# A change to a kernel

A Trainium2 kernel in raw Bass. Each change is traced through the code before it is run; then its result is given, and at the end why.

## The inputs

The reference program's inputs, by name, type and shape:

~~~text
x: float32 [1, 1024, 128]
ctx_1024: float32 [1, 6404, 128]
g_xattn: float32 [1]
g_ffn: float32 [1]
L0_xattn_Wq: float32 [128, 128]
L0_xattn_Wkv: float32 [16, 128]
L0_xattn_Wc: float32 [128, 128]
L0_ffn_rW1: float32 [128, 512]
L0_ffn_rb1: float32 [512]
L0_ffn_rW2: float32 [512, 512]
L0_ffn_rb2: float32 [512]
L0_ffn_rW3: float32 [512, 8]
L0_ffn_rb3: float32 [8]
L0_ffn_eW1: float32 [8, 128, 512]
L0_ffn_eb1: float32 [8, 512]
L0_ffn_eW2: float32 [8, 512, 128]
L0_ffn_eb2: float32 [8, 128]
~~~

## The kernel

This version passes the check below. Parts that the changes do not touch are left out, as marked.

~~~python
from contextlib import ExitStack
import concourse.bass as bass
from concourse import mybir
F32 = mybir.dt.float32
F32R = mybir.dt.float32r
BF16 = mybir.dt.bfloat16
U32 = mybir.dt.uint32
ALU = mybir.AluOpType
ACT = mybir.ActivationFunctionType
AX = mybir.AxisListType
P = 128
D = 128
TOK = 1024
NT = TOK // P
M = 6404
PAIRS = M // 2
NKV = -(-PAIRS // P)
TAIL = PAIRS - (NKV - 1) * P
H, DH = 16, 8
HALF = 512
NL = TOK // HALF
SCALE = 1.0 / (DH ** 0.5)
EPS = 1e-5
HID = 4 * D
KH = HID // P
E, TOPK = 8, 2
CAP = int(TOK / E * 1.25)
SLOTS = E * CAP
NS = SLOTS // P
NG, GH = 4, 4
RS = 32
W = 256
NQ = TOK // W
TQ = W // P
HB = HALF // W
NCH = 8
CH_ENDS = [2 * -(-PAIRS * (c + 1) // (2 * NCH)) for c in range(NCH)]
CHUNKS = [(0 if c == 0 else CH_ENDS[c - 1], CH_ENDS[c]) for c in range(NCH)]
CHUNK = max(e - b for b, e in CHUNKS)
MID = CHUNKS[NCH // 2][0]
NKG = -(-PAIRS // HALF)
LOWEST = -3.0e38
SEARCHED = NT - 2
STEP = CHUNKS[1][1] - CHUNKS[1][0]
LEAD = 5
FAR = 16384.0
def program(nc, x, ctx_mem, g_xattn, g_ffn, Wq, Wkv, Wc, rW1, rb1, rW2, rb2, rW3, rb3, eW1, eb1, eW2, eb2, out):
# ... lines 48 to 51 left out
    with ExitStack() as stack:
        def sb(name, shape, dt=F32):
            return stack.enter_context(nc.sbuf_tensor(name, shape, dt))
        def sem(name):
            return stack.enter_context(nc.semaphore(name))
        ps = stack.enter_context(nc.psum_tensor("ps", [P, 8 * HALF], F32))
        def bank(b, n=1):
            return ps[:, b * HALF:(b + n) * HALF]
        ident = sb("ident", [P, P])
# ... lines 61 to 64 left out
        C_WQ, C_WC, C_WKV, C_B, C_ROW = 0, 128, 256, 272, 320
# ... lines 66 to 85 left out
        def sba(name, shape, dt=F32):
            return attention.enter_context(nc.sbuf_tensor(name, shape, dt))
# ... lines 88 to 97 left out
        kd_blk = sba("kd_blk", [P, GH, HALF], F32R)
        q_rows = sba("q_rows", [P, NG, TOK], F32R)
        with ExitStack() as early:
            gain = early.enter_context(nc.sbuf_tensor("gain", [P, 3, CHUNK], F32))
            q_nat = early.enter_context(nc.sbuf_tensor("q_nat", [P, NT, D], F32))
            sel_hi = early.enter_context(nc.sbuf_tensor("sel_hi", [P, H, RS], F32R))
            sel_lo = early.enter_context(nc.sbuf_tensor("sel_lo", [P, H, RS], F32R))
            pick_p = early.enter_context(nc.sbuf_tensor("pick_p", [P, NT, P], BF16))
        k_blk = sba("k_blk", [P, GH, TOK], F32R)
        q_hi = sba("q_hi", [P, TOK], F32R)
        q_lo = sba("q_lo", [P, TOK], F32R)
# ... lines 109 to 117 left out
        at = sba("at", [P, 2], U32)
# ... lines 119 to 140 left out
        idx_b = sba("idx_b", [P, 2, NT], BF16)
        row_c = sba("row_c", [P, 3, NT])
        pad = sba("pad", [P, NT])
        row_s = sba("row_s", [P, NT])
        row_f = sba("row_f", [P, NT])
        row_u = sba("row_u", [P, NT], U32)
        uses = sba("uses", [P, NT])
        weight_v = sba("weight_v", [P, NT])
        k_a = sba("k_a", [P, 2, P], F32R)
        rr = sba("rr", [P, 1])
        ge = sba("ge", [P, 8])
        k_low = sba("k_low", [P, 1])
        k_sgn = sba("k_sgn", [P, 1])
        k_one = sba("k_one", [P, 1])
        v_ext = sba("v_ext", [P, NT, RS])
        mx = sba("mx", [P, NT, H])
        nm_hi = shared[0:H, 0:TOK]
        nm_lo = shared[0:H, TOK:2 * TOK]
        kd_a = shared[:, 2 * TOK:2 * TOK + HALF]
        chosen = kd_blk[:].bitcast(F32)[:, 0:2, 0:CHUNK]
        m_rows = [nc.dram_tensor(f"m_rows{i}", [P * NCH, CHUNK], F32) for i in range(SEARCHED)]
# ... lines 162 to 178 left out
        with ExitStack() as hidden:
            h1 = hidden.enter_context(nc.sbuf_tensor("h1", [P, KH, TOK], F32))
            h2 = hidden.enter_context(nc.sbuf_tensor("h2", [P, KH, TOK], F32))
# ... lines 182 to 225 left out
        fin = sb("fin", [P, NT, D])
        s_x = [sem(f"x_loaded{half}") for half in range(NL)]; s_kv = [sem(f"kv_loaded{j}") for j in range(6)]
        s_small = sem("small_loaded"); s_wql = sem("wq_loaded"); s_w = sem("weights_loaded")
        s_const = sem("pool_consts");
        s_cT = sem("consts_transposed"); s_cs = sem("consts_copied")
        s_ve = sem("variance_ready"); s_rstd = sem("rstd_ready"); s_xn = sem("xn_ready")
        s_xT = sem("xn_transposed"); s_xTs = sem("xnT_copied"); s_qp = sem("q_projected")
        s_qhi = sem("q_hi_ready"); s_qlo = sem("q_lo_ready")
        s_kvT = sem("kv_transposed"); s_khi = sem("kvt_hi_ready"); s_klo = sem("kvt_lo_ready")
        s_sc = sem("scores_ready"); s_scd = sem("score_gains_product"); s_rl = sem("gains_ready"); s_qn = sem("q_nat_ready"); s_pair = [sem("pair0_gathered"), sem("pair1_gathered")]; s_kd = sem("pairs_differenced"); s_qnp = sem("q_nat_product"); s_dots = sem("pair_products_ready"); s_kz = sem("key_blocks_zeroed"); s_scu = sem("scores_used"); s_idx = sem("idx_ready")
        s_diag = sem("diag_ready"); s_row = sem("id_row_product"); s_rowc = sem("id_row_copied")
        s_q4 = sem("q_rows_product"); s_qa = sem("q_rows_ready"); s_cr = sem("best_chunk_ready"); s_mst = [sem(f"m_rows_stored{i}") for i in range(SEARCHED)]; s_ch = [sem("chunk0_gathered"), sem("chunk1_gathered")]; s_own = sem("own_row_ready"); s_at = sem("winning_pair_ready"); s_dot = sem("dot_ready"); s_hits = sem("hits_ready")
        s_first = sem("first_ready"); s_slot = sem("slots_product"); s_pk = sem("picks_ready")
        s_rows = sem("rows_product"); s_count = sem("row_count_ready"); s_idxc = sem("row_list_ready")
        s_mem = [sem(f"mem_gathered{j}") for j in range(4)]
        s_mT = sem("mem_transposed"); s_mTs = sem("memT_copied"); s_mkv = sem("mkv_product")
        s_ka = sem("keys_rounded"); s_kb = sem("mkv_ready"); s_md = sem("memT_differences"); s_kdp = sem("key_differences_product"); s_kda = sem("key_differences_rounded"); s_kdb = sem("key_difference_blocks"); s_p1d = sem("rises_product"); s_p1r = sem("rises_ready")
        s_p1 = sem("logits_for_max_ready"); s_p1u = sem("logits_for_max_used")
        s_nmrow = [sem(f"minus_max_row{L}") for L in range(NQ)]
# ... lines 245 to 260 left out
        KV_PIECE = 5
# ... lines 262 to 265 left out
        def turns(c):
            upto = [2 * -(-e // HALF) for _, e in CHUNKS] + [2 * NKG]
            return range(0 if c < 0 else upto[c], upto[c + 1])
        def max_jobs(T):
            units = H // (2 if T <= 4 else 1)
            jobs = []
            for i in range(NT):
                jobs += [(i, u) for u in range(units)]
                if i:
                    jobs.insert(len(jobs) - units + 1, (i - 1, None))
            return jobs + [(NT - 1, None)]
        def by_rise(T, m):
            return max_jobs(T)[m][1] is not None and m in jobs_at(T, -1)
        def place_of(T, m):
            return m % (4 if m in jobs_at(T, -1) else 2)
        def rises_before(T, m):
            return sum(by_rise(T, k) for k in range(m))
        def heads_of(T, unit):
            hu = 2 if T <= 4 else 1
            g, j = divmod(unit * hu, GH)
            return g, j, j + hu
        def max_turns(T):
            jobs = max_jobs(T)
            return [jobs.index((TQ * (q + 1) - 1, None)) + 1 for q in range(NQ)]
        def jobs_at(T, step):
            n, steps = len(max_jobs(T)), NQ * NG * T
            def upto(x):
                return min(n, max_turns(T)[0] + LEAD + -(-(x + 1) * n // steps))
            return range(0 if step < 0 else upto(step - 1), upto(step))
        HIDDEN_AT = {0: [(1, 0)], 1: [(1, 1), (1, 2)], 2: [(1, 3)], 4: [(2, 0)], 6: [(2, 1)], 8: [(2, 2)]}
        def by_count(eng, emit):
            with eng.register("rows_" + str(eng.engine).split(".")[-1]) as reg:
                eng.wait_ge(s_count, 1)
                eng.reg_load(reg, n_rows[0:1, 0:1])
                n = eng.snap(reg, min_val=1, max_val=TOK)
                with eng.If(n <= 3 * P):
                    emit(3)
                with eng.Else():
                    with eng.If(n <= 4 * P):
                        emit(4)
                    with eng.Else():
                        emit(NT)
# ... lines 308 to 328 left out
            def minus_max_rows(T):
                for q, done in enumerate(max_turns(T)):
                    sp.wait_ge(s_p1u, done)
                    cols = slice(q * W, (q + 1) * W)
                    for r, src in ((3 * DH, nm_hi), (3 * DH + 1, nm_lo)):
                        sp.dma_start(q_rows[r:P:RS, :, cols].bitcast(F32), src[:, cols].bitcast(F32)
                                     ).then_inc(s_nmrow[q], 16)
# ... lines 336 to 342 left out
        def _(pool):
            n = [0]
            def link(ins):
                n[0] += 1
                ins.then_inc(s_pool, 1)
                pool.wait_ge(s_pool, n[0])
# ... lines 349 to 393 left out
            def gather_chunk(i):
                b2 = i % 2
                pool.wait_ge(s_cr, i + 1)
                pool.wait_ge(s_mst[i], 16 * NCH)
                pool.indirect_dma_start(out=chosen[:, b2, :], out_offset=None, in_=m_rows[i][:, :],
                                        in_offset=bass.IndirectOffsetOnAxis(ap=chunk_row[:, b2:b2 + 1], axis=0)
                                        ).then_inc(s_ch[b2], 16)
            def gather_pair(i):
                b2 = i % 2
                pool.wait_ge(s_at, i + 1)
                pool.indirect_dma_start(out=pair[:, b2, :], out_offset=None, in_=kv_pairs,
                                        in_offset=bass.IndirectOffsetOnAxis(ap=at[:, b2:b2 + 1], axis=0)
                                        ).then_inc(s_pair[b2], 16)
            def products_of(i):
                b2 = i % 2
                pool.wait_ge(s_pair[b2], 16 * (i // 2 + 1))
                link(pool.tensor_tensor(pair[:, b2, D:], pair[:, b2, D:], pair[:, b2, 0:D], ALU.subtract))
                pool.wait_ge(s_qn, i // 4 + 1)
                pool.tensor_tensor(pair[:, b2, 0:D], pair[:, b2, D:], q_nat[:, i, :], ALU.mult).then_inc(s_dots, 1)
            def index_of(i):
                link(pool.tensor_copy(at_f[:], at[:, i % 2:i % 2 + 1]))
                pool.wait_ge(s_dot, i + 1)
                link(pool.tensor_scalar(odd[:], dot[:, i % 2:i % 2 + 1], 0.0, None, ALU.is_gt))
                link(pool.tensor_scalar(idxf[:, i:i + 1], at_f[:], 2.0, odd[:, 0:1], ALU.mult, ALU.add))
                if i:
                    pool.wait_ge(s_row, i)
                pool.tensor_scalar(diag[:], ident[:], idxf[:, i:i + 1], None, ALU.mult).then_inc(s_diag, 1)
            def own_row(i):
                pool.wait_ge(s_rowc, i + 1)
                if i:
                    pool.wait_ge(s_hits, i)
                pool.tensor_tensor(own[:], id_row[:, i * P:(i + 1) * P], not_earlier[:], ALU.add).then_inc(s_own, 1)
            def first_of(i):
                pool.wait_ge(s_hits, i + 1)
                link(pool.tensor_tensor(hits_a[:, i:i + 1], hits_a[:, i:i + 1], hits_b[:, i:i + 1], ALU.add))
                link(pool.tensor_scalar(first[:, i:i + 1], hits_a[:, i:i + 1], 0.0, None, ALU.is_equal))
                pool.tensor_tensor(seen_f[:, i + 1:i + 2], seen_f[:, i:i + 1], first[:, i:i + 1], ALU.add
                                   ).then_inc(s_first, 1)
                pool.wait_ge(s_first, i + 1)
# ... lines 433 to 444 left out
                else:
                    index_of(i - 1)
                if i >= 2:
                    first_of(i - 2)
                if i == NT - 1:
                    own_row(i - 1)
                if i >= SEARCHED:
                    gather_pair(i)
            first_of(NT - 2)
            pool.memset(kd_blk[:].bitcast(F32), 0.0)
            def gather(T):
                pool.wait_ge(s_idxc, 1)
                for t in range(T):
                    if t >= 4:
                        pool.wait_ge(s_mT, t - 3)
                    pool.indirect_dma_start(out=mem[:, t, :], out_offset=None, in_=kv,
                                            in_offset=bass.IndirectOffsetOnAxis(ap=row_u[:, t:t + 1], axis=0)
                                            ).then_inc(s_mem[t % 4], 16)
                    if t == 2:
                        pool.memset(k_blk[:].bitcast(F32)[:, :, 0:T * P], 0.0).then_inc(s_kz, 1)
            by_count(pool, gather)
            for half in range(NL):
                pool.wait_ge(s_ve, NL + half + 1)
                t = slice(4 * half, 4 * half + 4)
                pool.tensor_tensor(rstd[:, t], var_eps[:, t], minus_half[:, t], ALU.pow).then_inc(s_rstd, 1)
            pool.wait_ge(s_x1, NT)
            link(pool.iota(tok1_i8[:], pattern=[[P, NT]], base=1, channel_multiplier=1))
            link(pool.tensor_copy(tok1[:], tok1_i8[:]))
            for k in range(4):
# ... lines 474 to 487 left out
        def _(act):
# ... lines 489 to 498 left out
            act.wait_ge(s_cT, 1)
            act.copy(consts[:, 0:D], ps[:, 3 * HALF:3 * HALF + D]).then_inc(s_cs, 1)
            def round_kv(jobs):
                for k in jobs:
                    g, part = divmod(k, 2)
                    act.wait_ge(s_kvT, k + 1)
                    cols = slice(g * HALF, min((g + 1) * HALF, PAIRS))
                    act.copy(kvt_hi[part][:, cols], ps[:, (6 + part) * HALF:(6 + part) * HALF + cols.stop - cols.start]
                             ).then_inc(s_khi, 1)
            def copy_turned(half):
                act.wait_ge(s_xT, half + 1)
                act.copy(xnT[:, half * HALF:(half + 1) * HALF], bank(q_bank[half])).then_inc(s_xTs, 1)
            def round_q(half):
                act.wait_ge(s_qp, half + 1)
                act.copy(q_hi[:, half * HALF:(half + 1) * HALF], bank(q_bank[half])).then_inc(s_qhi, 1)
            def copy_q_nat(half):
                act.wait_ge(s_qnp, half + 1)
                act.copy(q_nat[:, 4 * half:4 * half + 4, :], bank(6).rearrange("p (t e) -> p t e", t=4)).then_inc(s_qn, 1)
            first_turns = list(turns(-1))
            round_kv(first_turns[:1])
# ... lines 519 to 522 left out
            def index_row(i):
                act.wait_ge(s_row, i + 1)
                act.copy(id_row[:, i * P:(i + 1) * P], ps[:, 6 * HALF:6 * HALF + P]).then_inc(s_rowc, 1)
            def side_jobs(i):
                g, half = (i - 1) // NL, (i - 1) % NL
                act.wait_ge(s_q4, i)
                act.copy(q_rows[:, g, half * HALF:(half + 1) * HALF], bank(7)).then_inc(s_qa, 1)
            for i in range(NT):
                for c, (start, end) in enumerate(CHUNKS):
                    if i == 0 and c:
                        round_kv(turns(c))
                    m = i * NCH + c
                    act.wait_ge(s_scd, m + 1)
                    if m >= 3:
                        act.wait_ge(s_scu, m - 2)
                    b = (2 * (m % 3) + 1) * HALF
                    act.activation(gain[:, m % 3, 0:end - start], ps[:, b:b + end - start], ACT.Relu).then_inc(s_rl, 1)
                    if c == 2 and i >= 1:
                        side_jobs(i)
# ... lines 542 to 549 left out
                if i == 0:
                    copy_q_nat(0)
                    act.wait_ge(s_cT, 2)
                    act.copy(consts[:, D:C_ROW + 10], ps[:, 7 * HALF + D:7 * HALF + C_ROW + 10]).then_inc(s_cs, 1)
                    act.wait_ge(s_cs, 2)
                    act.activation(gates[:], consts[:, C_ROW + E:C_ROW + E + 2], ACT.Tanh).then_inc(s_cs, 1)
# ... lines 556 to 560 left out
                    for r in (0, 2):
                        act.copy(sel_hi[:, :, r * DH:(r + 1) * DH], head_dims).then_inc(s_cs, 1)
                    act.copy(sel_lo[:, :, DH:2 * DH], head_dims).then_inc(s_cs, 1)
            side_jobs(NT)
            index_row(NT - 2)
            index_row(NT - 1)
            def hidden_rows(layer, half, k):
                src, done, to, c = ((s_h1, s_h1s, h1, C_B + E * KH) if layer == 1 else
                                    (s_h2, s_h2s, h2, C_B + E * KH + KH))
                n = KH * half + k
                act.wait_ge(src, n + 1)
                act.activation(to[:, k, half * HALF:(half + 1) * HALF], bank(n % 4), ACT.Relu,
                               bias=consts[:, c + k:c + k + 1]).then_inc(done, 1)
            def attention_act(T):
                for t in range(T + 1):
                    if t < T:
                        act.wait_ge(s_mT, t + 1)
                        act.copy(memT[:, t * P:(t + 1) * P], ps[:, (t % 2) * HALF:(t % 2) * HALF + P]).then_inc(s_mTs, 1)
                    if t:
                        act.wait_ge(s_mkv, t)
                        if t >= 3:
                            act.wait_ge(s_kb, t - 2)
                        b = 2 + (t - 1) % 2
                        act.activation(k_a[:, (t - 1) % 2, :], ps[:, b * HALF:b * HALF + P], ACT.Identity,
                                       scale=k_sgn[:, 0:1], bias=k_one[:, 0:1]).then_inc(s_ka, 1)
                act.wait_ge(s_kdp, 1)
                act.activation(kd_a[:, 0:T * P // 2], ps[:, 0:T * P // 2], ACT.Identity, scale=k_sgn[:, 0:1]
                               ).then_inc(s_kda, 1)
                steps, n = NG * T, 0
                def rise_of(m):
                    if by_rise(T, m):
                        act.wait_ge(s_p1d, rises_before(T, m) + 1)
                        w = (2 if T <= 4 else 1) * T * P // 2
                        b = (2 * place_of(T, m) + 1) * HALF
                        act.activation(rise[:, place_of(T, m), 0:w], ps[:, b:b + w], ACT.Relu).then_inc(s_p1r, 1)
                for m in jobs_at(T, -1):
                    rise_of(m)
                def copy_av(group):
                    q, g = divmod(group, NG)
                    act.wait_ge(s_avd, (group + 1) * T)
                    if q >= 2:
                        act.wait_ge(s_avT, TQ * (q - 1))
                    act.copy(av[:, q % 2, g, :], ps[:, 6 * HALF:6 * HALF + W]).then_inc(s_avc, 1)
                for period in range(1, NQ + 2):
                    for s in range(steps):
# ... lines 606 to 608 left out
                        if period >= 2 and s >= 3 and (s - 3) % 4 == 0 and (s - 3) // 4 < TQ:
                            act.wait_ge(s_attT, TQ * (period - 2) + (s - 3) // 4 + 1)
                            act.copy(attT[:], ps[:, 7 * HALF:7 * HALF + P]).then_inc(s_attTs, 1)
                        take = jobs_at(T, (period - 1) * steps + s) if period <= NQ else ()
                        for m in take[:1]:
                            rise_of(m)
                        if period <= NQ:
# ... lines 616 to 618 left out
                            for b in range(GH // HB):
                                act.wait_ge(s_lg, n + 1)
                                act.activation(probs[:, u % 2, b * HB:(b + 1) * HB, :], bank(4 + n % 2), ACT.Exp,
                                               scale=SCALE).then_inc(s_ex, 1)
                                n += 1
                        for m in take[1:]:
# ... lines 625 to 628 left out
                        if period == NQ + 1 and s == 0:
                            act.wait_ge(s_xT, NL + 1)
                            act.copy(xnT[:, 0:HALF], bank(4)).then_inc(s_xTs, 1)
                        if period == NQ + 1 and s == 3:
                            for layer, k in HIDDEN_AT[s - 1]:
                                hidden_rows(layer, 0, k)
            by_count(act, attention_act)
            act.wait_ge(s_x1, NT)
            act.copy(xn_hi[:, 0:4, :], xn[:, 0:4, :]).then_inc(s_xh, 1)
            hidden_rows(2, 0, 3)
            act.wait_ge(s_xT, NL + 2)
            act.copy(xnT[:, HALF:], bank(5)).then_inc(s_xTs, 1)
            for k in range(KH):
                hidden_rows(1, 1, k)
            act.copy(xn_hi[:, 4:, :], xn[:, 4:, :]).then_inc(s_xh, 1)
            for k in range(KH):
                hidden_rows(2, 1, k)
            act.wait_ge(s_m8, NL)
            act.activation(e8[:], below_top[:], ACT.Exp).then_inc(s_e8, 1)
            for b in range(3):
                w = min(HALF, SLOTS - b * HALF)
                act.wait_ge(s_tr, b + 1)
                act.copy(tok_of[:, b * HALF:b * HALF + w], ps[:, b * HALF:b * HALF + w]).then_inc(s_trc, 1)
            for b in range(3):
                w = min(HALF, SLOTS - b * HALF)
                act.wait_ge(s_putu, (b + 1) * NT)
                act.copy(dT[:, b * HALF:b * HALF + w], ps[:, b * HALF:b * HALF + w]).then_inc(s_dTs, 1)
            for e in range(E + 2):
                for k in (range(KH) if e < E else ()):
# ... lines 658 to 663 left out
                if e >= 2 and e - 2 in groups:
                    act.wait_ge(s_iw, 1)
                    act.wait_ge(s_eT, groups.index(e - 2) + 1)
                    for n, t in enumerate(done_with[e - 2]):
                        act.activation(eo[:, t, 0, :], ps[:, 6 * HALF + n * P:6 * HALF + (n + 1) * P], ACT.Identity,
                                       scale=info[:, 1, t:t + 1]).then_inc(s_eh, 1)
        @block.vector
        def _(dve):
            n = [0]
            def link(ins):
                n[0] += 1
                ins.then_inc(s_dve, 1)
                dve.wait_ge(s_dve, n[0])
            def normalise(src, tiles, phase):
                dve.wait_ge(s_rstd, phase)
                for i in tiles:
                    dve.tensor_scalar(xn[:, i, :], src[:, i, :], mv[:, i, 0:1], rstd[:, i:i + 1],
                                      ALU.subtract, ALU.mult).then_inc(s_xn, 1)
# ... lines 682 to 696 left out
            def kvt_lows(jobs):
                for k in jobs:
                    g, part = divmod(k, 2)
                    dve.wait_ge(s_khi, k + 1)
                    cols = slice(g * HALF, min((g + 1) * HALF, PAIRS))
                    dve.tensor_tensor(kvt_lo[part][:, cols], ps[:, (6 + part) * HALF:(6 + part) * HALF + cols.stop - cols.start],
                                      kvt_hi[part][:, cols], ALU.subtract).then_inc(s_klo, 1)
            def low_q(half):
                dve.wait_ge(s_qhi, half + 1)
                cols = slice(half * HALF, (half + 1) * HALF)
                dve.tensor_tensor(q_lo[:, cols], bank(q_bank[half]), q_hi[:, cols], ALU.subtract).then_inc(s_qlo, 1)
# ... lines 708 to 711 left out
            def dot_of(i):
                dve.wait_ge(s_dots, i + 1)
                dve.tensor_reduce(dot[:, i % 2:i % 2 + 1], pair[:, i % 2, 0:D], AX.X, ALU.add).then_inc(s_dot, 1)
            def hits_of(i):
                if i:
                    dve.wait_ge(s_diag, i + 1)
                    dve.wait_ge(s_rowc, i)
                    dve.wait_ge(s_hits, i)
                    dve.tensor_scalar(junk[:, P:P + i * P], id_row[:, 0:i * P], idxf[:, i:i + 1], 0.0, ALU.is_equal,
                                      ALU.add, accum_out=hits_a[:, i:i + 1])
                dve.wait_ge(s_own, i + 1)
                dve.tensor_scalar(junk[:, 0:P], own[:], idxf[:, i:i + 1], 0.0, ALU.is_equal, ALU.add,
                                  accum_out=hits_b[:, i:i + 1]).then_inc(s_hits, 1)
            kvt_lows(turns(0))
            def best_of(i, c):
                if i < SEARCHED:
                    return best[:, i % 2, 0, c:c + 1]
                return best[:, i % 2, 1 + c // 4, c % 4:c % 4 + 1]
            def find_in_chunk(i):
                b2 = i % 2
                dve.wait_ge(s_ch[b2], 16 * (i // 2 + 1))
                link(dve.max_index(at8[:, b2, 0, :], best8[:, b2, 0, :], chosen[:, b2, :]))
                dve.scalar_tensor_tensor(out=at[:, b2:b2 + 1], in0=chunk8[:, b2, 0:1], scalar=float(STEP),
                                         in1=at8[:, b2, 0, 0:1], op0=ALU.mult, op1=ALU.add).then_inc(s_at, 1)
            for i in range(NT):
                b2 = i % 2
                for c, (start, end) in enumerate(CHUNKS):
# ... lines 739 to 761 left out
                    if i == 1 and c == 4:
                        low_q(1)
                dve.wait_ge(s_scu, (i + 1) * NCH)
                if i < SEARCHED:
                    link(dve.max(best8[:, b2, 0, :], best[:, b2, 0, :]))
# ... lines 767 to 769 left out
                else:
                    link(dve.max(best8[:, b2, 1, :], best[:, b2, 2, :]))
                    dve.max_index(at8[:, b2, 1, :], best8[:, b2, 1, :], m_all[b2][:, MID:PAIRS]).then_inc(s_idx, 1)
                    n[0] += 1
                    dve.tensor_tensor(later[:], best8[:, b2, 1, 0:1], best8[:, b2, 0, 0:1], ALU.is_gt).then_inc(s_dve, 1)
                    dve.wait_ge(s_idx, 2 * (i - SEARCHED + 1))
                    link(dve.scalar_tensor_tensor(out=apart[:], in0=at8[:, b2, 1, 0:1], scalar=float(MID),
                                                  in1=at8[:, b2, 0, 0:1], op0=ALU.add, op1=ALU.subtract))
# ... lines 778 to 780 left out
            i, b2 = NT - 1, (NT - 1) % 2
            dve.wait_ge(s_pair[b2], 16 * NT // 2)
            link(dve.tensor_tensor(pair[:, b2, D:], pair[:, b2, D:], pair[:, b2, 0:D], ALU.subtract))
            link(dve.tensor_tensor(pair[:, b2, 0:D], pair[:, b2, D:], q_nat[:, i, :], ALU.mult))
# ... lines 785 to 789 left out
            dve.wait_ge(s_row, i)
            dve.tensor_scalar(diag[:], ident[:], idxf[:, i:i + 1], None, ALU.mult).then_inc(s_diag, 1)
            link(dve.tensor_scalar(junk[:, P:P + i * P], id_row[:, 0:i * P], idxf[:, i:i + 1], 0.0, ALU.is_equal,
                                   ALU.add, accum_out=hits_a[:, i:i + 1]))
# ... lines 794 to 829 left out
            def attention_dve(T):
                n = [0]
                def link(ins):
                    n[0] += 1
                    ins.then_inc(s_dveb, 1)
                    dve.wait_ge(s_dveb, n[0])
                for t in range(T):
                    n[0] += 1
                    if t:
                        dve.wait_ge(s_dveb, n[0] - 1)
                    dve.tensor_scalar(junk[:], id_row[:], row_f[:, t:t + 1], 0.0, ALU.is_equal, ALU.add,
                                      accum_out=uses[:, t:t + 1]).then_inc(s_dveb, 1)
                dve.wait_ge(s_dveb, n[0])
                link(dve.tensor_tensor(weight_v[:, 0:T], uses[:, 0:T], row_c[:, 2, 0:T], ALU.mult))
                dve.wait_ge(s_kz, 1)
                hk = T * P // 2
                for t in range(T):
                    if t == T - 1:
                        dve.wait_ge(s_mTs, T)
                        dve.tensor_tensor(memT_d[:, 0:hk], memT[:, hk:2 * hk], memT[:, 0:hk], ALU.subtract
                                          ).then_inc(s_md, 1)
                    dve.wait_ge(s_ka, t + 1)
                    c, b, bv = slice(t * P, (t + 1) * P), (2 + t % 2) * HALF, (4 + t % 2) * HALF
                    for j in range(GH):
                        r = slice(RS * j, RS * (j + 1))
                        dve.scalar_tensor_tensor(out=k_blk[r, j, c], in0=ps[r, b:b + P], scalar=k_low[r, 0:1],
                                                 in1=k_a[r, t % 2, :].bitcast(F32), op0=ALU.mult, op1=ALU.add)
                    dve.tensor_copy(v_ext[:, t, DH:DH + 1], weight_v[:, t:t + 1])
                    dve.tensor_scalar(v_ext[:, t, 0:DH], ps[:, bv:bv + DH], weight_v[:, t:t + 1], None, ALU.mult
                                      ).then_inc(s_kb, 1)
                dve.wait_ge(s_kdp, 1)
                dve.wait_ge(s_kda, 1)
                for j in range(GH):
                    r = slice(RS * j, RS * (j + 1))
                    last = dve.scalar_tensor_tensor(out=kd_blk[r, j, 0:hk], in0=ps[r, 0:hk], scalar=k_low[r, 0:1],
                                                    in1=kd_a[r, 0:hk].bitcast(F32), op0=ALU.mult, op1=ALU.add)
                last.then_inc(s_kdb, 1)
                jobs, steps = max_jobs(T), NG * T
                hu = 2 if T <= 4 else 1
                def max_job(m):
                    i, unit = jobs[m]
                    dve.wait_ge(s_p1, m + 1)
                    if unit is not None and by_rise(T, m):
                        dve.wait_ge(s_p1r, rises_before(T, m) + 1)
                        g, j0, j1 = heads_of(T, unit)
# ... lines 875 to 1037 left out
            def out_rows(c):
                t, b = slice(2 * c, 2 * c + 2), combine_at(2 * c)
                low = ps[:, b:b + HALF].rearrange("p (t k d) -> p t k d", t=2, k=2)[:, :, 1, :]
                dve.wait_ge(s_acc, c + 1)
                dve.tensor_tensor(fin[:, t, :], low, acc[:, t, :], ALU.add).then_inc(s_fin, 2)
# ... lines 1043 to 1051 left out
        def _(pe):
# ... lines 1053 to 1056 left out
            def turn_kv(jobs):
                for k in jobs:
                    g, part = divmod(k, 2)
                    if k >= 2:
                        pe.wait_ge(s_klo, k - 1)
                    for t in range(4 * g, min(4 * g + 4, NKV)):
                        pe.wait_ge(s_kd, t // KV_PIECE + 1)
                        r = P if t < NKV - 1 else TAIL
                        col = (6 + part) * HALF + (t - 4 * g) * P
                        last = pe.transpose(ps[:, col:col + r], kv_nat[0:r, t, part, :], ident[0:r, 0:r])
                    last.then_inc(s_kvT, 1)
            def turn_x(half):
                pe.wait_ge(s_xn, 4 * (half + 1))
                for t in range(4):
                    last = pe.transpose(ps[:, q_bank[half] * HALF + t * P:q_bank[half] * HALF + (t + 1) * P],
                                        xn[:, 4 * half + t, :], ident[:])
                last.then_inc(s_xT, 1)
            def project_q(half):
                pe.wait_ge(s_xTs, half + 1)
                pe.matmul(bank(q_bank[half]), consts[:, C_WQ:C_WQ + D], xnT[:, half * HALF:(half + 1) * HALF],
                          start=True, stop=True).then_inc(s_qp, 1)
            def project_q_nat(half):
                pe.wait_ge(s_qlo, half + 1)
                for t in range(4):
                    last = pe.matmul(ps[:, 6 * HALF + t * P:6 * HALF + (t + 1) * P],
                                     xnT[:, half * HALF + t * P:half * HALF + (t + 1) * P], consts[:, C_WQ:C_WQ + D],
                                     start=True, stop=True)
                last.then_inc(s_qnp, 1)
# ... lines 1085 to 1091 left out
            def small_operands():
                pe.wait_ge(s_const, 2)
                pe.wait_ge(s_small, 16 * 9)
                pe.wait_ge(s_klo, 2 * NKG)
                pe.transpose(ps[:, b7 + C_WC:b7 + C_WC + D], wc_nat[:], ident[:])
                pe.transpose(ps[:, b7 + C_WKV:b7 + C_WKV + 2 * DH], wkv_nat[:], ident[0:2 * DH, 0:2 * DH])
                nb = E * KH + 2 * KH + E
                pe.transpose(ps[:, b7 + C_B:b7 + C_B + nb], bias_nat[:], ident[0:nb, 0:nb])
                pe.matmul(ps[:, b7 + C_ROW:b7 + C_ROW + 10], ones[0:1, :], row10[:], start=True, stop=True
                          ).then_inc(s_cT, 1)
            def index_row(i):
                pe.wait_ge(s_diag, i + 1)
                if i:
                    pe.wait_ge(s_rowc, i)
                else:
                    pe.wait_ge(s_qn, NL)
                pe.matmul(ps[:, 6 * HALF:6 * HALF + P], ones[:], diag[:], start=True, stop=True).then_inc(s_row, 1)
            def side_jobs(i):
                g, half = (i - 1) // NL, (i - 1) % NL
                heads, cols = slice(GH * g, GH * (g + 1)), slice(half * HALF, (half + 1) * HALF)
                pe.wait_ge(s_cs, 7)
                pe.wait_ge(s_qlo, half + 1)
                if i >= 2:
                    pe.wait_ge(s_qa, i - 1)
                pe.matmul(bank(7), sel_hi[:, heads, :].rearrange("p j r -> p (j r)"), q_hi[:, cols], start=True, stop=False)
                pe.matmul(bank(7), sel_lo[:, heads, :].rearrange("p j r -> p (j r)"), q_lo[:, cols], start=False, stop=True
                          ).then_inc(s_q4, 1)
            for i in range(NT):
                q_h, q_l = q_hi[:, i * P:(i + 1) * P], q_lo[:, i * P:(i + 1) * P]
                for c, (start, end) in enumerate(CHUNKS):
# ... lines 1122 to 1128 left out
                    if m >= 3:
                        pe.wait_ge(s_scu, m - 2)
                    for part, done in ((1, s_scd), (0, s_sc)):
                        b = (2 * (m % 3) + part) * HALF
# ... lines 1133 to 1135 left out
                        pe.matmul(o, q_h, lo, start=False, stop=False)
                        pe.matmul(o, q_l, hi, start=False, stop=True).then_inc(done, 1)
                    if c == 2 and i >= 1:
                        side_jobs(i)
                    if c == 5 and i >= 2:
                        index_row(i - 2)
                    if i == 1 and c == 0:
                        pe.wait_ge(s_qn, 1)
                        turn_x(1)
                    if i == 1 and c == 3:
# ... lines 1146 to 1158 left out
            pe.matmul(sl, below_b[:], first[:], start=True, stop=False)
            pe.matmul(sl, all_b[:], seen_f[:], start=False, stop=True).then_inc(s_slot, 1)
            pe.wait_ge(s_scu, NT * NCH)
            for i in range(NT):
                pe.wait_ge(s_pk, i + 1)
# ... lines 1164 to 1178 left out
                                     start=(c == 0), stop=(c == KH - 1))
                last.then_inc(s_h2, 1)
            def turn_xn(half):
                pe.wait_ge(s_xn, NT + 4 * (half + 1))
                for t in range(4):
                    last = pe.transpose(ps[:, (4 + half) * HALF + t * P:(4 + half) * HALF + (t + 1) * P],
                                        xn[:, 4 * half + t, :], ident[:])
                last.then_inc(s_xT, 1)
            def attention_pe(T):
                for t in range(T + 1):
                    if t < T:
                        pe.wait_ge(s_mem[t % 4], 16 * (t // 4 + 1))
                        if t >= 2:
                            pe.wait_ge(s_mTs, t - 1)
                        pe.transpose(ps[:, (t % 2) * HALF:(t % 2) * HALF + P], mem[:, t, :], ident[:]).then_inc(s_mT, 1)
                    if t:
                        k = t - 1
                        pe.wait_ge(s_mTs, t)
                        if k >= 2:
                            pe.wait_ge(s_kb, k - 1)
                        else:
                            pe.wait_ge(s_idxc, 1)
                        b, bv = (2 + k % 2) * HALF, (4 + k % 2) * HALF
                        pe.matmul(ps[:, b:b + P], wk_rep[:].rearrange("p j r -> p (j r)"), memT[:, k * P:(k + 1) * P],
                                  start=True, stop=True)
                        pe.matmul(ps[:, bv:bv + DH], memT[:, k * P:(k + 1) * P], consts[:, C_WKV + DH:C_WKV + 2 * DH],
                                  start=True, stop=True).then_inc(s_mkv, 1)
                hk = T * P // 2
                pe.wait_ge(s_md, 1)
                pe.matmul(ps[:, 0:hk], wk_rep[:].rearrange("p j r -> p (j r)"), memT_d[:, 0:hk], start=True, stop=True
                          ).then_inc(s_kdp, 1)
                pe.wait_ge(s_kb, T)
                pe.wait_ge(s_kdb, 1)
                pe.wait_ge(s_qa, NT)
                jobs, steps, n = max_jobs(T), NG * T, 0
                hu = 2 if T <= 4 else 1
                def weigh(u):
                    group, t = divmod(u, T)
                    pe.wait_ge(s_ex, (GH // HB) * (u + 1))
                    if t == 0 and group:
                        pe.wait_ge(s_avc, group)
                    for j in range(GH):
                        last = pe.matmul(ps[RS * j:RS * (j + 1), 6 * HALF:6 * HALF + W], v_ext[:, t, :],
                                         probs[:, u % 2, j, :], start=(t == 0), stop=(t == T - 1),
                                         skip_group_check=True)
                    last.then_inc(s_avd, 1)
# ... lines 1225 to 1312 left out
            def router_products(tiles):
                for i in tiles:
                    pe.wait_ge(s_h2s, KH * (i // 4 + 1))
                    for c in range(KH):
                        o = (6 + i // 4) * HALF + (i % 4) * E
                        last = pe.matmul(ps[:, o:o + E], h2[:, c, i * P:(i + 1) * P],
                                         rw3_sb[:, c, :], start=(c == 0), stop=(c == KH - 1))
                    last.then_inc(s_r, 1)
# ... lines 1321 to 1398 left out
_INS = ['x', 'ctx_1024', 'g_xattn', 'g_ffn', 'L0_xattn_Wq', 'L0_xattn_Wkv', 'L0_xattn_Wc', 'L0_ffn_rW1', 'L0_ffn_rb1',
        'L0_ffn_rW2', 'L0_ffn_rb2', 'L0_ffn_rW3', 'L0_ffn_rb3', 'L0_ffn_eW1', 'L0_ffn_eb1', 'L0_ffn_eW2', 'L0_ffn_eb2']
def kernel(**inputs):
# ... lines 1402 to 1407 left out
    for name in _INS:
        a = _np.ascontiguousarray(inputs[name])
        arrays[f"in_{name}_dram"] = a
        args.append(nc.dram_tensor(f"in_{name}_dram", a.shape, _mybir.dt.from_np(a.dtype), kind="ExternalInput").ap())
    args.append(nc.dram_tensor("out_0_dram", (1, TOK, D), _mybir.dt.float32, kind="ExternalOutput").ap())
# ... lines 1413 to 1416 left out
~~~

## The check

Each version is built for the chip and then run in the instruction-level simulator with its race detector on. The run must end, and the outputs must be finite and agree with the reference within bounds. A version can fail by a data race, a semaphore race, a deadlock, NaN or inf, wrong values, a read of memory that it has not written, or a refusal by the build. The simulator fills memory that was never written with NaN and refuses most reads of bytes that still belong to an earlier tile.

## Change 1, to the kernel above

~~~diff
--- before.py
+++ after.py
@@ -147,6 +147,9 @@
         uses = sba("uses", [P, NT])
         weight_v = sba("weight_v", [P, NT])
         k_a = sba("k_a", [P, 2, P], F32R)
+        own_rows = q_lo[:, 0:GH * P].rearrange("p (j r) -> p j r", j=GH)
+        k_rows = q_hi[:, 0:2 * P].rearrange("p (b k) -> p b k", b=2)
+        kd_rows = q_hi[:, HALF:2 * HALF]
         rr = sba("rr", [P, 1])
         ge = sba("ge", [P, 8])
         k_low = sba("k_low", [P, 1])
@@ -232,7 +235,7 @@
         s_xT = sem("xn_transposed"); s_xTs = sem("xnT_copied"); s_qp = sem("q_projected")
         s_qhi = sem("q_hi_ready"); s_qlo = sem("q_lo_ready")
         s_kvT = sem("kv_transposed"); s_khi = sem("kvt_hi_ready"); s_klo = sem("kvt_lo_ready")
-        s_sc = sem("scores_ready"); s_scd = sem("score_gains_product"); s_rl = sem("gains_ready"); s_qn = sem("q_nat_ready"); s_pair = [sem("pair0_gathered"), sem("pair1_gathered")]; s_kd = sem("pairs_differenced"); s_qnp = sem("q_nat_product"); s_dots = sem("pair_products_ready"); s_kz = sem("key_blocks_zeroed"); s_scu = sem("scores_used"); s_idx = sem("idx_ready")
+        s_sc = sem("scores_ready"); s_scd = sem("score_gains_product"); s_rl = sem("gains_ready"); s_qn = sem("q_nat_ready"); s_pair = [sem("pair0_gathered"), sem("pair1_gathered")]; s_kd = sem("pairs_differenced"); s_qnp = sem("q_nat_product"); s_dots = sem("pair_products_ready"); s_or = sem("own_rows_ready"); s_kr = sem("key_rows_ready"); s_km = sem("key_blocks_product"); s_kbl = sem("key_blocks_ready"); s_kdr = sem("key_difference_rows_ready"); s_kdm = sem("key_difference_blocks_product"); s_scu = sem("scores_used"); s_idx = sem("idx_ready")
         s_diag = sem("diag_ready"); s_row = sem("id_row_product"); s_rowc = sem("id_row_copied")
         s_q4 = sem("q_rows_product"); s_qa = sem("q_rows_ready"); s_cr = sem("best_chunk_ready"); s_mst = [sem(f"m_rows_stored{i}") for i in range(SEARCHED)]; s_ch = [sem("chunk0_gathered"), sem("chunk1_gathered")]; s_own = sem("own_row_ready"); s_at = sem("winning_pair_ready"); s_dot = sem("dot_ready"); s_hits = sem("hits_ready")
         s_first = sem("first_ready"); s_slot = sem("slots_product"); s_pk = sem("picks_ready")
@@ -451,7 +454,13 @@
                 if i >= SEARCHED:
                     gather_pair(i)
             first_of(NT - 2)
-            pool.memset(kd_blk[:].bitcast(F32), 0.0)
+            pool.wait_ge(s_pair[(NT - 1) % 2], 16 * (NT // 2))
+            pool.wait_ge(s_qa, NT)
+            link(pool.memset(own_rows.bitcast(F32), 0.0))
+            for j in range(GH):
+                r = slice(RS * j, RS * (j + 1))
+                link(pool.tensor_copy(own_rows[r, j, r], ident[r, r]))
+            pool.sem_inc(s_or, 1)
             def gather(T):
                 pool.wait_ge(s_idxc, 1)
                 for t in range(T):
@@ -460,8 +469,6 @@
                     pool.indirect_dma_start(out=mem[:, t, :], out_offset=None, in_=kv,
                                             in_offset=bass.IndirectOffsetOnAxis(ap=row_u[:, t:t + 1], axis=0)
                                             ).then_inc(s_mem[t % 4], 16)
-                    if t == 2:
-                        pool.memset(k_blk[:].bitcast(F32)[:, :, 0:T * P], 0.0).then_inc(s_kz, 1)
             by_count(pool, gather)
             for half in range(NL):
                 pool.wait_ge(s_ve, NL + half + 1)
@@ -572,6 +579,11 @@
                 act.activation(to[:, k, half * HALF:(half + 1) * HALF], bank(n % 4), ACT.Relu,
                                bias=consts[:, c + k:c + k + 1]).then_inc(done, 1)
             def attention_act(T):
+                hk = T * P // 2
+                def key_blocks(t):
+                    act.wait_ge(s_km, t + 1)
+                    act.copy(k_blk[:, :, t * P:(t + 1) * P], bank(6 + t % 2).rearrange("p (j k) -> p j k", j=GH)
+                             ).then_inc(s_kbl, 1)
                 for t in range(T + 1):
                     if t < T:
                         act.wait_ge(s_mT, t + 1)
@@ -579,13 +591,19 @@
                     if t:
                         act.wait_ge(s_mkv, t)
                         if t >= 3:
-                            act.wait_ge(s_kb, t - 2)
+                            act.wait_ge(s_kr, t - 2)
                         b = 2 + (t - 1) % 2
                         act.activation(k_a[:, (t - 1) % 2, :], ps[:, b * HALF:b * HALF + P], ACT.Identity,
                                        scale=k_sgn[:, 0:1], bias=k_one[:, 0:1]).then_inc(s_ka, 1)
+                    if t >= 2:
+                        key_blocks(t - 2)
                 act.wait_ge(s_kdp, 1)
-                act.activation(kd_a[:, 0:T * P // 2], ps[:, 0:T * P // 2], ACT.Identity, scale=k_sgn[:, 0:1]
-                               ).then_inc(s_kda, 1)
+                act.activation(kd_a[:, 0:hk], ps[:, 0:hk], ACT.Identity, scale=k_sgn[:, 0:1]).then_inc(s_kda, 1)
+                key_blocks(T - 1)
+                for j in (0, 1):
+                    act.wait_ge(s_kdm, j + 1)
+                    last = act.copy(kd_blk[:, j, 0:hk], ps[:, (2 + j) * HALF:(2 + j) * HALF + hk])
+                last.then_inc(s_kdb, 1)
                 steps, n = NG * T, 0
                 def rise_of(m):
                     if by_rise(T, m):
@@ -841,7 +859,6 @@
                                       accum_out=uses[:, t:t + 1]).then_inc(s_dveb, 1)
                 dve.wait_ge(s_dveb, n[0])
                 link(dve.tensor_tensor(weight_v[:, 0:T], uses[:, 0:T], row_c[:, 2, 0:T], ALU.mult))
-                dve.wait_ge(s_kz, 1)
                 hk = T * P // 2
                 for t in range(T):
                     if t == T - 1:
@@ -849,20 +866,22 @@
                         dve.tensor_tensor(memT_d[:, 0:hk], memT[:, hk:2 * hk], memT[:, 0:hk], ALU.subtract
                                           ).then_inc(s_md, 1)
                     dve.wait_ge(s_ka, t + 1)
-                    c, b, bv = slice(t * P, (t + 1) * P), (2 + t % 2) * HALF, (4 + t % 2) * HALF
-                    for j in range(GH):
-                        r = slice(RS * j, RS * (j + 1))
-                        dve.scalar_tensor_tensor(out=k_blk[r, j, c], in0=ps[r, b:b + P], scalar=k_low[r, 0:1],
-                                                 in1=k_a[r, t % 2, :].bitcast(F32), op0=ALU.mult, op1=ALU.add)
+                    b, bv = (2 + t % 2) * HALF, (4 + t % 2) * HALF
+                    if t >= 2:
+                        dve.wait_ge(s_km, t - 1)
+                    dve.scalar_tensor_tensor(out=k_rows[:, t % 2, :], in0=ps[:, b:b + P], scalar=k_low[:, 0:1],
+                                             in1=k_a[:, t % 2, :].bitcast(F32), op0=ALU.mult, op1=ALU.add
+                                             ).then_inc(s_kr, 1)
                     dve.tensor_copy(v_ext[:, t, DH:DH + 1], weight_v[:, t:t + 1])
                     dve.tensor_scalar(v_ext[:, t, 0:DH], ps[:, bv:bv + DH], weight_v[:, t:t + 1], None, ALU.mult
                                       ).then_inc(s_kb, 1)
                 dve.wait_ge(s_kdp, 1)
                 dve.wait_ge(s_kda, 1)
-                for j in range(GH):
-                    r = slice(RS * j, RS * (j + 1))
-                    last = dve.scalar_tensor_tensor(out=kd_blk[r, j, 0:hk], in0=ps[r, 0:hk], scalar=k_low[r, 0:1],
-                                                    in1=kd_a[r, 0:hk].bitcast(F32), op0=ALU.mult, op1=ALU.add)
+                dve.scalar_tensor_tensor(out=kd_rows[:, 0:hk], in0=ps[:, 0:hk], scalar=k_low[:, 0:1],
+                                         in1=kd_a[:, 0:hk].bitcast(F32), op0=ALU.mult, op1=ALU.add).then_inc(s_kdr, 1)
+                for j in (2, 3):
+                    dve.wait_ge(s_kdm, j + 1)
+                    last = dve.tensor_copy(kd_blk[:, j, 0:hk], ps[:, (2 + j) * HALF:(2 + j) * HALF + hk])
                 last.then_inc(s_kdb, 1)
                 jobs, steps = max_jobs(T), NG * T
                 hu = 2 if T <= 4 else 1
@@ -1185,6 +1204,15 @@
                                         xn[:, 4 * half + t, :], ident[:])
                 last.then_inc(s_xT, 1)
             def attention_pe(T):
+                def key_blocks(t):
+                    pe.wait_ge(s_kr, t + 1)
+                    if t >= 2:
+                        pe.wait_ge(s_kbl, t - 1)
+                    for j in range(GH):
+                        last = pe.matmul(ps[:, (6 + t % 2) * HALF + j * P:(6 + t % 2) * HALF + (j + 1) * P],
+                                         own_rows[:, j, :], k_rows[:, t % 2, :], start=True, stop=True)
+                    last.then_inc(s_km, 1)
+                pe.wait_ge(s_or, 1)
                 for t in range(T + 1):
                     if t < T:
                         pe.wait_ge(s_mem[t % 4], 16 * (t // 4 + 1))
@@ -1203,12 +1231,20 @@
                                   start=True, stop=True)
                         pe.matmul(ps[:, bv:bv + DH], memT[:, k * P:(k + 1) * P], consts[:, C_WKV + DH:C_WKV + 2 * DH],
                                   start=True, stop=True).then_inc(s_mkv, 1)
+                    if t >= 2:
+                        key_blocks(t - 2)
                 hk = T * P // 2
                 pe.wait_ge(s_md, 1)
                 pe.matmul(ps[:, 0:hk], wk_rep[:].rearrange("p j r -> p (j r)"), memT_d[:, 0:hk], start=True, stop=True
                           ).then_inc(s_kdp, 1)
+                key_blocks(T - 1)
+                pe.wait_ge(s_kdr, 1)
                 pe.wait_ge(s_kb, T)
-                pe.wait_ge(s_kdb, 1)
+                for j in range(GH):
+                    pe.matmul(ps[:, (2 + j) * HALF:(2 + j) * HALF + hk], own_rows[:, j, :], kd_rows[:, 0:hk],
+                              start=True, stop=True).then_inc(s_kdm, 1)
+                pe.wait_ge(s_kbl, T)
+                pe.wait_ge(s_kdb, 2)
                 pe.wait_ge(s_qa, NT)
                 jobs, steps, n = max_jobs(T), NG * T, 0
                 hu = 2 if T <= 4 else 1
~~~

### Trace

1. The diff, hunk by hunk.
- Three aliases, all F32R: `own_rows` over `q_lo[:, 0:512]`, `k_rows` over `q_hi[:, 0:256]`, `kd_rows` over `q_hi[:, 512:1024]`.
- `s_kz` goes. `s_or`, `s_kr`, `s_km`, `s_kbl`, `s_kdr` and `s_kdm` are added.
- Pool: the `kd_blk` memset is replaced by waits on `s_pair[1]` and `s_qa`, a memset and four copies into `own_rows`, and `sem_inc(s_or, 1)`.
- Pool: the `k_blk` memset is removed.
- ACT: `key_blocks` copies bank 6 or 7 into `k_blk`. The wait before the `k_a` write moves from `s_kb` to `s_kr`. Banks 2 and 3 are copied to `kd_blk[:, 0:2]`.
- DVE: the `s_kz` wait goes. One full-width op writes `k_rows` and one writes `kd_rows`. Banks 4 and 5 are copied to `kd_blk[:, 2:4]`.
- PE: `key_blocks` writes banks 6 and 7, and four matmuls write banks 2 to 5. The wait on `s_kdb` rises from 1 to 2.

2. Is `own_rows` written while `q_lo` is still read? The printed readers are the score matmuls and `side_jobs` on PE. Pool waits `s_qa >= 8`, raised by ACT's `side_jobs(NT)`, which waited `s_q4 >= 8`. That increment sits on the matmul reading `q_lo`. The Trainium skill (TensorE: Matmul & The Clock Gate) states that matmuls finish in program order, so earlier side jobs are done. PE's call of `side_jobs(NT)` lies in lines left out. The other new wait, `s_pair[1] >= 64`, follows `gather_pair(7)`, which needs `s_at >= 8`. DVE computes that after `dve.wait_ge(s_scu, (i + 1) * NCH)` with i = 7, so all 64 score groups are consumed. The count agrees with DVE's `16 * NT // 2` = 64. Both reader sets are covered.

3. Pool's own chain. Each write goes through `link`, so the memset completes before the copies and the last copy before `sem_inc(s_or, 1)`. The copies start at partitions 0, 32, 64 and 96, with input and output on the same partitions. The copies write F32R directly, and the memset uses the same bitcast form as the removed ones. PE reads only after `pe.wait_ge(s_or, 1)`. The wait on `s_qa` cannot close a cycle on printed lines, since ACT's `side_jobs(NT)` precedes `index_row(NT - 2)` and needs nothing later from Pool.

4. Are `k_rows` and `kd_rows` free of `q_hi` readers? The first write follows `s_ka >= 1`, which follows `s_mkv >= 1`, a PE matmul issued after every matmul that reads `q_hi`. DVE's `low_q` reads are earlier, and PE waited on `s_qlo` for them. Slot reuse with T = 3: t = 2 overwrites slot 0 after `s_km >= 1`, the end of `key_blocks(0)`, its reader. With T = 8, t = 7 waits `s_km >= 6`, which is `key_blocks(5)`, slot 1. With hk at most 512, `kd_rows[:, 0:hk]` stays within columns 512 to 1023.

5. ACT's changed wait. The write of `k_a` slot (t−1)%2 for key k = t−1 must follow the DVE read for k−2. `s_kr >= t - 2` means DVE trip t−3 = k−2 has finished that read. For t = 3 this is `s_kr >= 1`, trip 0, slot 0. The slot matches.

6. Banks 6 and 7 in `key_blocks`. Trip t writes bank 6 + t%2, four disjoint 128-column groups, each with `start=True, stop=True`. The Trainium skill (PSUM — Partial Sum Buffer) states that a group start clears status bits, not data, so finished groups survive. Reuse: t = 2 waits `s_kbl >= 1`, ACT's copy of bank 6 for t = 0. First use: ACT last reads bank 7 in `side_jobs(NT)` and bank 6 in `index_row(NT - 1)`. `s_qa >= 8` reaches PE through `s_or`. For bank 6, ACT's later `s_ka` increment feeds `s_kr >= 1`. Another completion edge would run through `s_rowc >= 8`, and the DVE lines 794 to 829 that precede the read of all `id_row` are left out. The banks of the slot and row products are not printed either; PE waits `s_idxc >= 1` before k = 0.

7. Deadlock, T = 3. PE trip 2: the k = 1 product, then `key_blocks(0)` needs `s_kr >= 1`; DVE trip 0 needs only `s_ka >= 1`. PE trip 3 needs `s_kb >= 1`, then `key_blocks(1)` needs `s_kr >= 2`. ACT trip 2 writes `k_a` for k = 1 and then waits `s_km >= 1`. DVE trip 2 raises `s_md` after `s_mTs >= 3`, copied at the start of ACT trip 2, then waits `s_ka >= 3` and `s_km >= 1`. After the loop PE raises `s_kdp`, then `key_blocks(2)` needs `s_kr >= 3` and `s_kbl >= 1`. ACT writes `kd_a`, DVE raises `s_kdr`, PE raises `s_kdm` four times. For T = 8, `key_blocks(7)` waits `s_kbl >= 6`, given in ACT trip 7. Every wait is met.

8. The four matmuls into banks 2 to 5. Readers of banks 2 and 3 are ACT (`s_ka`) and the DVE `k_rows` op; `s_kr >= T` covers both. Banks 4 and 5 are read by the `v_ext` op, covered by `s_kb >= T`. ACT reads bank 2 at `s_kdm >= 1` while PE writes bank 3, and DVE reads bank 4 at `s_kdm >= 3` while PE writes bank 5. No two engines meet in one bank. Bank 0 is read by DVE only after `s_kda`.

9. `s_kdb` now has two unordered incrementers, ACT and DVE, one each. Can a wait be met by different increments? The printed wait is 2, which needs both. Any other wait on it would lie in lines left out. Each increment sits on the second copy of its pair, on a strict FIFO queue, the form the removed four-op loop used; the two copies write disjoint blocks.

10. Does the removed zeroing leave anything unwritten or unordered? With `own_rows[:, j, :]` as a diagonal mask, the product keeps rows 32j to 32j+31 and writes zeros elsewhere, so `k_blk[:, :, 0:T*P]` and `kd_blk[:, :, 0:hk]` are fully written. The old code read all 128 rows of these inputs across j, so no new NaN source enters 0·x. The old `kd_blk` memset covered columns past hk; its readers are left out. `chosen` aliases `kd_blk`; its last reader `find_in_chunk(5)` precedes `s_at >= 8`, which reaches the copies through `s_pair`, `s_or` and `s_kdm`. `k_blk` is allocated after the `early` tiles are released. Their readers come before `s_or` or `s_idxc`, both waited on by PE ahead of `s_km`.

11. Values. `k_rows` holds the same F32R result once written into `k_blk`, and multiplying by exactly 1 and adding zeros should return it. No SBUF is added.

12. Weighing. No printed line gives a fault certain on any schedule. The possible ones are a refusal over the F32R mask written by Pool, a semaphore report on `s_kdb`, and the first write to bank 6. The riskiest new access is the overwrite of `q_lo` by Pool, closed by `pool.wait_ge(s_qa, NT)` and the `s_pair` wait before it. The version is expected to pass.

Verdict before the run: it passes the check (chance of passing: 66 in 100).

### Result

The version passed the check. It also gave the right result on a Trainium2 chip.

## Why change 1 passed

A near version failed with a data race:

~~~text
RaceCondition: Serialization hazard (Pool instruction with Q7 core 2 reading SBUF partitions 32-47 then Pool instruction with Q7 core 0 reading SBUF partitions 32-47): the earlier instruction completes at semaphore $130 >= 64 and engine Pool has only waited for $130 >= 48 when the current instruction issues; two Q7 cores both reading, or both writing, the same 16 SBUF partitions at the same time can corrupt data and hang the Pool engine (seen on trn2 hardware). Make the Pool engine wait for the earlier instruction's completion before it issues the current one.
Earlier instruction:
[cut]
~~~

From that version to this one:

~~~diff
--- before.py
+++ after.py
@@ -455,10 +455,11 @@
                     gather_pair(i)
             first_of(NT - 2)
+            pool.wait_ge(s_pair[(NT - 1) % 2], 16 * (NT // 2))
             pool.wait_ge(s_qa, NT)
             link(pool.memset(own_rows.bitcast(F32), 0.0))
             for j in range(GH):
                 r = slice(RS * j, RS * (j + 1))
-                last = pool.tensor_copy(own_rows[r, j, r], ident[r, r])
-            last.then_inc(s_or, 1)
+                link(pool.tensor_copy(own_rows[r, j, r], ident[r, r]))
+            pool.sem_inc(s_or, 1)
             def gather(T):
                 pool.wait_ge(s_idxc, 1)
~~~

The fragile place is on Pool itself. `gather_pair(7)` issues an indirect DMA whose offsets come from `at`, and in the near version Pool does not wait for it; DVE does, with `16 * NT // 2`. The new copies `own_rows[r, j, r]` from `ident[r, r]` start at partitions 0, 32, 64 and 96.

The rule comes from the message: two Q7 cores must not both read, or both write, the same 16 partitions at once. On trn2 this has been seen to corrupt data and hang the engine, as the message says; the near version was not run on a chip. Its semaphore completes at 64 and was waited to 48. This fits `s_pair[1]`: gathers 1, 3, 5 and 7 give 64, and `products_of(5)` waits 16·3 = 48. The earlier instruction is likely `gather_pair(7)`, with core 2 on partitions 32-47. The later is likely the j = 1 copy, with core 0 on partitions 32-47. The line `pool.wait_ge(s_pair[(NT - 1) % 2], 16 * (NT // 2))` waits for 64 and closes it.

The Trainium skill (GPSIMD Engine Reference) says consecutive Pool instructions are no barrier between cores.

In the original kernel, the `kd_blk` memset at that point started at partition 0, so each core likely stayed on its own partitions. Whether the `link` on each copy is needed once the wait stands: not run.

The trace in hindsight. The pass was reached with the deciding line given the wrong role. Steps 2 and 12 read the `s_pair` wait as ordering the score reads of `q_lo`; `gather_pair(7)` already waits `s_at >= 8`, which gives that order. Step 3 listed the copies' start partitions but never set them against `gather_pair(7)`, which would still be in flight there without the `s_pair` wait. Steps 4 to 9 closed the slot, bank and semaphore risks, except the first write to bank 6 and `s_kdb`, which steps 6 and 9 left partly open.

Steps 2, 3, 6, 9 and 10 rested partly on left-out lines. The result settles the three doubts of step 12: the build accepted the F32R mask written by Pool, and neither `s_kdb` nor the first write to bank 6 was reported.

To carry over. When a change adds a Pool instruction that starts at a partition other than 0, list the earlier Pool instructions that may still be in flight, indirect DMAs included. Where one of them and the new one can have two Q7 cores both reading, or both writing, the same 16 partitions, check that a wait by Pool or an explicit drain covers its full completion before the new one is issued.
